# A change to a kernel

A Trainium2 kernel in Tile for eight cores. Each change is traced through the code before it is run; then its result is given, and at the end why.

## The inputs

From the reference program:

~~~python
kernel_name = 'mk_adj_ffn_d1_adj_r2_cd444f'
~~~

The reference program's inputs, by name, type and shape, before any split over the cores:

~~~text
x: bfloat16 [128, 128, 128]
adj: bfloat16 [128, 128, 128]
L0_gnn_W: bfloat16 [128, 128]
L0_gnn_b: bfloat16 [128]
L0_gnn_alpha: bfloat16 [1]
L0_ffn_gamma: bfloat16 [128]
L0_ffn_beta: bfloat16 [128]
L0_ffn_Wr: bfloat16 [128, 8]
L0_ffn_br: bfloat16 [8]
L0_ffn_W1: bfloat16 [8, 128, 256]
L0_ffn_b1: bfloat16 [8, 256]
L0_ffn_W2: bfloat16 [8, 256, 128]
L0_ffn_b2: bfloat16 [8, 128]
~~~

## The kernel

This version passes the check below. Lines that stand in the diff are not repeated here, as marked.

~~~python
# ... lines 1 to 3 stand in the diff
F32 = mybir.dt.float32
BF16 = mybir.dt.bfloat16
ALU = mybir.AluOpType
ACTF = mybir.ActivationFunctionType
ENG = mybir.EngineType
N_CORES = 8
NB = 16
P = 128
E = 8
NU = 2 * E
# ... lines 14 to 52 stand in the diff
            g.xb = t("xb", [P, B, P], F32)
            g.hs = t("hs", [P, B, P], BF16)
            g.x1 = t("x1", [P, B, P], F32)
            g.y = t("y", [P, B, P], BF16)
# ... lines 57 to 66 stand in the diff
                setattr(g, n, t(n, [P, B, E], F32))
            g.wv = t("wv", [P, B, E], BF16)
            gs.append(g)
        def load_a(g, eng):
# ... lines 71 to 76 stand in the diff
        gam = const.tile([P, 1], BF16, name="gam")
        bet = const.tile([P, 1], BF16, name="bet")
        wr = const.tile([P, E], BF16, name="wr")
        br = const.tile([1, E], BF16, name="br")
        b2 = const.tile([E, P], BF16, name="b2")
        b1r = const.tile([E, 2 * P], BF16, name="b1r")
        w1 = const.tile([P, E, 2 * P], BF16, name="w1")
# ... lines 84 to 108 stand in the diff
        ones1 = const.tile([1, P], BF16, name="ones1")
# ... lines 110 to 115 stand in the diff
        wrg = const.tile([P, E], F32, name="wrg")
        wr_hi = const.tile([P, E], BF16, name="wr_hi")
        wr_lo = const.tile([P, E], BF16, name="wr_lo")
        brb = const.tile([P, E], F32, name="brb")
        b1c = const.tile([P, E, 2], F32, name="b1c")
# ... lines 121 to 290 stand in the diff
        def send(g):
            for arm in tc.SwitchCoreId([ENG.Pool], n=128):
# ... lines 293 to 299 stand in the diff
                rank, root = root_of(arm)
                if rank == 0:
                    total = 0
                    cc.wait_entry_barrier(synchronizes=[recv[g.i][:]])
# ... lines 304 to 389 stand in the diff
~~~

## The check

Each version is built for the chip and then run in the instruction-level simulator with its race detector on. The run must end, and the outputs must be finite and agree with the reference within bounds. A version can fail by a data race, a semaphore race, a deadlock, NaN or inf, wrong values, a read of memory that it has not written, or a refusal by the build. The simulator fills memory that was never written with NaN and refuses most reads of bytes that still belong to an earlier tile. Tile gives a tile its slot at its first write; tiles of one tag take their slots in the order in which the code first writes them, while other ready work may be reordered; a deadlock over slots is found when the kernel is built.

## Change 1, to the kernel above

~~~diff
--- before.py
+++ after.py
@@ -1,3 +1,4 @@
+from contextlib import ExitStack
 from concourse import bass, mybir
 from concourse.kernels.custom_comms.operand import get_peer_info
 from concourse.libnrt import PhysicalAddress, logical_to_physical_core_id
@@ -14,39 +15,115 @@
 LN_EPS = 1e-5
 FFN_EPS = 1e-5
 ALPHA_MIN = 1e-10
-GROUPS = ((0, 4), (4, 4), (8, 4), (12, 4))
+GROUPS = ((0, 2), (2, 4), (6, 4), (10, 4), (14, 2))
 NG = len(GROUPS)
-HW_LAG = 3
-DOWN_LAG = 6
+T_FIRST = 10.5
+STEP = {2: 0.45, 4: 0.68}
+SLOTS = {"s": 3, "h": 3, "y": 2, "hg": 20, "hw": 10}
+LAT = {"pe": 0.2, "act": 0.19, "dve": 0.17, "pool": 0.1, "sp": 1.9, "ext": 0.0}
+SAME = {"pe": 0.0, "act": 0.06, "dve": 0.13, "pool": 0.1, "sp": 0.0}
 def input_shard_spec():
     chip = ("core_a", "core_b", "hbm")
     return {"x": (chip, None, None), "adj": (chip, None, None)}
+class Task:
+    def __init__(self, engs, fn, deps=(), due=None, alloc=None, free=(), at=0.0):
+        self.engs = engs
+        self.fn, self.deps, self.due = fn, [d for d in deps if d is not None], due
+        self.alloc, self.free, self.at = alloc, free, at
+        self.eng = self.end = None
+        self.succ = []
+def plan(tasks):
+    for t in tasks:
+        for d in t.deps:
+            d.succ.append(t)
+    seen = {}
+    def due(t):
+        if t in seen:
+            return seen[t]
+        best = t.due if t.due is not None else 1e9
+        for u in t.succ:
+            cost = min(u.engs.values())
+            best = min(best, due(u) - 1.5 * (cost + 0.2))
+        seen[t] = best
+        return best
+    for t in tasks:
+        due(t)
+    left = {t: len(t.deps) for t in tasks}
+    pend = [t for t in tasks if not t.deps]
+    slots = dict(SLOTS)
+    freed = []
+    busy = {e: 0.0 for e in ("pe", "act", "dve", "pool", "sp")}
+    order, now = [], 0.0
+    n_left = len(tasks)
+    def ready_at(t, eng):
+        r = t.at
+        for d in t.deps:
+            r = max(r, d.end + (SAME[eng] if d.eng == eng else LAT[d.eng]))
+        return r
+    while n_left:
+        for f in [f for f in freed if f[0] <= now]:
+            slots[f[1]] += 1
+            freed.remove(f)
+        for eng in busy:
+            if busy[eng] > now:
+                continue
+            cand = [t for t in pend if eng in t.engs and ready_at(t, eng) <= now
+                    and (t.alloc is None or slots[t.alloc] > 0)]
+            if not cand:
+                continue
+            first = [t for t in cand if next(iter(t.engs)) == eng]
+            pool = first
+            if not first:
+                other = [t for t in cand if busy[next(iter(t.engs))] > now + 0.05]
+                pool = sorted(other, key=lambda t: seen[t])[1:] if eng == "pool" else other
+            if not pool:
+                continue
+            t = min(pool, key=lambda t: seen[t])
+            pend.remove(t)
+            t.eng, t.end = eng, now + t.engs[eng]
+            busy[eng] = t.end
+            if t.alloc:
+                slots[t.alloc] -= 1
+            for p in t.free:
+                freed.append((t.end + 0.2, p))
+            order.append(t)
+            n_left -= 1
+            for u in t.succ:
+                left[u] -= 1
+                if not left[u]:
+                    pend.append(u)
+        now += 0.02
+        assert now < 500.0
+    return order
 def kernel(tc, ins, outs):
     nc = tc.nc
     out = outs[0]
     x, adj = ins["x"], ins["adj"]
-    from contextlib import ExitStack
     with ExitStack() as es:
         const = es.enter_context(tc.sbuf_pool(name="const", bufs=1))
         grp = es.enter_context(tc.sbuf_pool(name="grp", bufs=1))
-        hgp = es.enter_context(tc.sbuf_pool(name="hgp", bufs=14))
-        hwp = es.enter_context(tc.sbuf_pool(name="hwp", bufs=8))
-        ps_s = es.enter_context(tc.psum_pool(name="ps_s", bufs=3))
-        ps_h = es.enter_context(tc.psum_pool(name="ps_h", bufs=3))
-        ps_y = es.enter_context(tc.psum_pool(name="ps_y", bufs=2))
-        recv = [grp.tile([P, N_CORES - 1, B, P], BF16, name=f"recv{gi}") for gi, (b0, B) in enumerate(GROUPS)]
+        hgp = es.enter_context(tc.sbuf_pool(name="hgp", bufs=SLOTS["hg"]))
+        hwp = es.enter_context(tc.sbuf_pool(name="hwp", bufs=SLOTS["hw"]))
+        ps_s = es.enter_context(tc.psum_pool(name="ps_s", bufs=SLOTS["s"]))
+        ps_h = es.enter_context(tc.psum_pool(name="ps_h", bufs=SLOTS["h"]))
+        ps_y = es.enter_context(tc.psum_pool(name="ps_y", bufs=SLOTS["y"]))
+        recv = [grp.tile([P, N_CORES - 1, B // 2, 2 * P], BF16, name=f"recv{gi}") for gi, (b0, B) in enumerate(GROUPS)]
         cc = es.enter_context(tc.collective(replica_groups=[list(range(8))], shared_outs=[r[:] for r in recv], sems=NG))
         es.enter_context(tc.manual_schedule(engines={ENG.PE, ENG.Activation, ENG.DVE, ENG.Pool, ENG.SP}))
         class G:
             pass
         gs = []
+        first_due = T_FIRST
         for gi, (b0, B) in enumerate(GROUPS):
             g = G()
-            g.i, g.b0, g.B, g.T = gi, b0, B, B * P
+            g.i, g.b0, g.B, g.R, g.T = gi, b0, B, B // 2, B * P
+            g.due0, g.step = first_due, STEP[B]
+            first_due += NU * g.step
             def t(name, shape, dt, gi=gi):
                 return grp.tile(shape, dt, name=f"{name}{gi}")
             g.a = t("a", [P, B, P], BF16)
             g.x = t("x", [P, B, P], BF16)
+            g.xp = t("xp", [P, g.R, 2, P], BF16)
             g.at = t("at", [P, B, P], BF16)
             g.us = t("us", [P, B, P], BF16)
             g.dg = t("dg", [P, B, P], BF16)
@@ -57,10 +134,12 @@
             g.yT = t("yT", [P, B * P], BF16)
             g.wT8 = t("wT8", [E, B * P], BF16)
             g.wB = t("wB", [P, E, B * P], BF16)
-            g.xo = t("xo", [P, B, P], BF16)
-            for n in ("deg", "adeg", "q", "rs", "d", "nm", "sm", "df", "cv", "var", "sm2", "df2", "cv2", "var2", "rs2",
+            g.xo = t("xo", [P, g.R, 2, P], BF16)
+            for n in ("adeg", "q", "rs", "d", "nm", "sm", "df", "cv", "var", "sm2", "df2", "cv2", "var2", "rs2",
                       "nm2", "hsum"):
                 setattr(g, n, t(n, [P, B], F32))
+            g.dcp = t("dcp", [P, 2 * B], F32)
+            g.deg = t("deg", [P, 2 * B], F32)
             g.st = t("st", [P, B, 6], F32)
             g.st2 = t("st2", [P, B, 6], F32)
             for n in ("lg", "mx", "z", "th", "mk"):
@@ -71,6 +150,9 @@
             eng.dma_start(out=g.a[:], in_=adj[g.b0:g.b0 + g.B].rearrange("b n m -> n b m"))
         def load_x(g, eng):
             eng.dma_start(out=g.x[:], in_=x[g.b0:g.b0 + g.B].rearrange("b n f -> n b f"))
+        def load_xp(g, eng):
+            eng.dma_start(out=g.xp[:].rearrange("p r j f -> p r (j f)"),
+                          in_=x[g.b0:g.b0 + g.B].flatten().rearrange("(r q k) -> q r k", q=P, k=2 * P))
         w_raw = const.tile([P, P], BF16, name="w_raw")
         bbc = const.tile([P, P], BF16, name="bbc")
         al = const.tile([P, 1], BF16, name="al")
@@ -84,25 +166,31 @@
         w2 = const.tile([P, E, 2, P], BF16, name="w2")
         load_a(gs[0], nc.sync)
         load_x(gs[0], nc.scalar)
-        nc.scalar.dma_start(out=al[:], in_=ins["L0_gnn_alpha"][:].partition_broadcast(P))
-        nc.scalar.dma_start(out=w_raw[:], in_=ins["L0_gnn_W"][:, :])
+        nc.sync.dma_start(out=al[:], in_=ins["L0_gnn_alpha"][:].partition_broadcast(P))
+        nc.sync.dma_start(out=w_raw[:], in_=ins["L0_gnn_W"][:, :])
         nc.sync.dma_start(out=gam[:], in_=ins["L0_ffn_gamma"][:].unsqueeze(1))
-        nc.sync.dma_start(out=w1[:], in_=ins["L0_ffn_W1"][:, :, :].rearrange("e d h -> d e h"))
+        load_xp(gs[0], nc.sync)
         load_a(gs[1], nc.sync)
         load_x(gs[1], nc.sync)
+        nc.sync.dma_start(out=w1[:], in_=ins["L0_ffn_W1"][:, :, :].rearrange("e d h -> d e h"))
+        load_a(gs[2], nc.sync)
+        load_x(gs[2], nc.sync)
         nc.sync.dma_start(out=w2[:], in_=ins["L0_ffn_W2"][:, :, :].rearrange("e (h c) d -> h e c d", c=2))
-        for g in gs[2:]:
+        load_xp(gs[1], nc.sync)
+        load_xp(gs[2], nc.sync)
+        for g in gs[3:]:
             load_a(g, nc.sync)
             load_x(g, nc.sync)
+            load_xp(g, nc.sync)
         ident = const.tile([P, P], BF16, name="ident")
         nc.gpsimd.memset(ident[:], 1.0)
         nc.gpsimd.affine_select(out=ident[:], in_=ident[:], compare_op=ALU.is_equal, fill=0.0,
                                 base=0, pattern=[[-1, P]], channel_multiplier=1)
         mhalf = const.tile([P, NB], F32, name="mhalf")
         nc.gpsimd.memset(mhalf[:], -0.5)
-        nc.gpsimd.dma_start(out=bbc[:], in_=ins["L0_gnn_b"][:].partition_broadcast(P))
         nc.gpsimd.dma_start(out=bet[:], in_=ins["L0_ffn_beta"][:].unsqueeze(1))
         nc.gpsimd.dma_start(out=wr[:], in_=ins["L0_ffn_Wr"][:, :])
+        nc.gpsimd.dma_start(out=bbc[:], in_=ins["L0_gnn_b"][:].partition_broadcast(P))
         nc.gpsimd.dma_start(out=b1r[:], in_=ins["L0_ffn_b1"][:, :])
         nc.gpsimd.dma_start(out=br[:], in_=ins["L0_ffn_br"][:].unsqueeze(0))
         nc.gpsimd.dma_start(out=b2[:], in_=ins["L0_ffn_b2"][:, :])
@@ -110,6 +198,8 @@
         nc.vector.memset(ones1[:], 1.0)
         onec = const.tile([P, 1], BF16, name="onec")
         nc.vector.memset(onec[:], 1.0)
+        warm = const.tile([P, 1], F32, name="warm")
+        nc.scalar.activation(out=warm[:], in_=onec[:], func=ACTF.Gelu)
         alf = const.tile([P, 1], F32, name="alf")
         gamf = const.tile([P, 1], F32, name="gamf")
         wT = const.tile([P, P], BF16, name="wT")
@@ -121,170 +211,218 @@
         w1g = const.tile([P, E, 2, P], BF16, name="w1g")
         b2h = const.tile([E, P], BF16, name="b2h")
         w2h = const.tile([P, E, 2, P], BF16, name="w2h")
-        def a0(g):
-            g.at_ps = ps_s.tile([P, g.B, P], BF16, name="at_ps", tag="s")
-            for b in range(g.B):
-                nc.tensor.transpose(g.at_ps[:, b, :], g.a[:, b, :], ident[:])
-            for b in range(g.B):
-                nc.vector.bn_stats(out=g.st[:, b, :], in_=g.x[:, b, :])
-        def a1(g):
-            nc.scalar.copy(out=g.at[:], in_=g.at_ps[:])
-            stats(g.st, g.sm, g.df, g.cv, g.var)
-            nc.vector.tensor_scalar(out=g.var[:], in0=g.var[:], scalar1=1.0 / P, scalar2=LN_EPS, op0=ALU.mult, op1=ALU.add)
-        def a2(g):
-            g.deg_ps = ps_s.tile([P, g.B], F32, name="deg_ps", tag="s")
-            for b in range(g.B):
-                nc.tensor.matmul(g.deg_ps[:, b:b + 1], lhsT=g.at[:, b, :], rhs=onec[:], start=True, stop=True)
-            nc.gpsimd.tensor_tensor(out=g.xb[:], in0=g.x[:], in1=bbc[:].unsqueeze(1).to_broadcast([P, g.B, P]), op=ALU.add)
-        def a3(g):
-            nc.vector.tensor_copy(out=g.df[:], in_=g.deg_ps[:])
-            nc.vector.scalar_tensor_tensor(out=g.deg[:], in0=g.df[:], scalar=0.0, in1=g.df[:],
-                                           op0=ALU.is_equal, op1=ALU.add)
-            nc.vector.tensor_mul(out=g.q[:], in0=g.var[:], in1=g.deg[:])
-            nc.vector.tensor_scalar(out=g.adeg[:], in0=g.deg[:], scalar1=alf[:], scalar2=None, op0=ALU.mult)
-        def a4(g):
-            nc.gpsimd.tensor_tensor(out=g.rs[:], in0=g.q[:], in1=mhalf[:, :g.B], op=ALU.pow)
-            nc.gpsimd.affine_select(out=g.dg[:], in_=g.adeg[:].unsqueeze(2).to_broadcast([P, g.B, P]),
-                                    compare_op=ALU.is_equal, fill=0.0, base=0, pattern=[[0, g.B], [-1, P]],
-                                    channel_multiplier=1)
-        def a5(g):
-            nc.vector.scalar_tensor_tensor(out=g.nm[:], in0=g.sm[:], scalar=-0.5, in1=g.rs[:], op0=ALU.mult, op1=ALU.mult)
-        def a6(g, eng):
-            for b in range(g.B):
-                eng.tensor_scalar(out=g.us[:, b, :], in0=g.x[:, b, :], scalar1=g.rs[:, b:b + 1],
-                                  scalar2=g.nm[:, b:b + 1], op0=ALU.mult, op1=ALU.add)
-            nc.gpsimd.tensor_tensor(out=g.d[:], in0=g.deg[:], in1=mhalf[:, :g.B], op=ALU.pow)
-        def stats(st, sm, df, cv, var):
-            nc.vector.tensor_sub(out=df[:], in0=st[:, :, 1], in1=st[:, :, 4])
-            nc.vector.tensor_add(out=cv[:], in0=st[:, :, 2], in1=st[:, :, 5])
-            nc.vector.tensor_add(out=sm[:], in0=st[:, :, 1], in1=st[:, :, 4])
-            nc.vector.scalar_tensor_tensor(out=df[:], in0=df[:], scalar=32.0, in1=df[:], op0=ALU.mult, op1=ALU.mult)
-            nc.vector.tensor_add(out=var[:], in0=df[:], in1=cv[:])
-        def b0_(g):
-            g.h_ps = ps_s.tile([P, g.B, P], F32, name="h_ps", tag="s")
-            for b in range(g.B):
-                nc.tensor.matmul(g.h_ps[:, b, :], lhsT=g.us[:, b, :], rhs=g.at[:, b, :], start=True, stop=False)
-                nc.tensor.matmul(g.h_ps[:, b, :], lhsT=g.us[:, b, :], rhs=g.dg[:, b, :], start=False, stop=True)
-        def b1_(g):
-            nc.scalar.copy(out=g.hs[:], in_=g.h_ps[:])
-        def b2_(g):
-            g.o_ps = ps_s.tile([P, g.B, P], F32, name="o_ps", tag="s")
-            for b in range(g.B):
-                nc.tensor.matmul(g.o_ps[:, b, :], lhsT=g.hs[:, b, :], rhs=wT[:], start=True, stop=True)
-        def b3_(g):
-            for b in range(g.B):
-                nc.vector.scalar_tensor_tensor(out=g.x1[:, b, :], in0=g.o_ps[:, b, :], scalar=g.d[:, b:b + 1],
-                                               in1=g.xb[:, b, :], op0=ALU.mult, op1=ALU.add)
-        def b4_(g):
-            for b in range(g.B):
-                nc.vector.bn_stats(out=g.st2[:, b, :], in_=g.x1[:, b, :])
-            stats(g.st2, g.sm2, g.df2, g.cv2, g.var2)
-            nc.vector.tensor_scalar(out=g.var2[:], in0=g.var2[:], scalar1=(1.0 + FFN_EPS) / P,
-                                    scalar2=LN_EPS * FFN_EPS, op0=ALU.mult, op1=ALU.add)
-        def b5_(g):
-            nc.gpsimd.tensor_tensor(out=g.rs2[:], in0=g.var2[:], in1=mhalf[:, :g.B], op=ALU.pow)
-        def b6_(g):
-            nc.vector.scalar_tensor_tensor(out=g.nm2[:], in0=g.sm2[:], scalar=-0.5, in1=g.rs2[:],
-                                           op0=ALU.mult, op1=ALU.mult)
-            for b in range(g.B):
-                nc.vector.tensor_scalar(out=g.y[:, b, :], in0=g.x1[:, b, :], scalar1=g.rs2[:, b:b + 1],
-                                        scalar2=g.nm2[:, b:b + 1], op0=ALU.mult, op1=ALU.add)
-        def b7_(g):
-            g.yt_ps = ps_s.tile([P, g.B, P], BF16, name="yt_ps", tag="s")
-            for b in range(g.B):
-                nc.tensor.transpose(g.yt_ps[:, b, :], g.y[:, b, :], ident[:])
-        def b8_(g):
-            nc.scalar.copy(out=g.yT[:].rearrange("p (b n) -> p b n", b=g.B), in_=g.yt_ps[:])
-        def b9_(g):
-            g.l_ps = ps_s.tile([P, g.B, E], F32, name="l_ps", tag="s")
-            for b in range(g.B):
-                nc.tensor.matmul(g.l_ps[:, b, :], lhsT=g.yT[:, b * P:(b + 1) * P], rhs=wr_hi[:], start=True, stop=False)
-                nc.tensor.matmul(g.l_ps[:, b, :], lhsT=g.yT[:, b * P:(b + 1) * P], rhs=wr_lo[:], start=False, stop=True)
-        def b10_(g):
-            nc.vector.tensor_tensor(out=g.lg[:], in0=g.l_ps[:], in1=brb[:].unsqueeze(1).to_broadcast([P, g.B, E]), op=ALU.add)
-            for b in range(g.B):
-                nc.vector.max(out=g.mx[:, b, :], in_=g.lg[:, b, :])
-            nc.vector.tensor_add(out=g.hsum[:], in0=g.mx[:, :, 0], in1=g.mx[:, :, 1])
-            nc.vector.scalar_tensor_tensor(out=g.z[:], in0=g.lg[:], scalar=2.0,
-                                           in1=g.hsum[:].unsqueeze(2).to_broadcast([P, g.B, E]),
-                                           op0=ALU.mult, op1=ALU.subtract)
-            nc.vector.tensor_tensor(out=g.mk[:], in0=g.lg[:], in1=g.mx[:, :, 1:2].to_broadcast([P, g.B, E]), op=ALU.is_ge)
-        def b11_(g):
-            nc.scalar.activation(out=g.th[:], in_=g.z[:], func=ACTF.Tanh, scale=0.5)
-        def b12_(g):
-            nc.vector.scalar_tensor_tensor(out=g.wv[:], in0=g.th[:], scalar=1.0, in1=g.mk[:], op0=ALU.add, op1=ALU.mult)
-        def b13_(g):
-            g.w_ps = ps_s.tile([E, g.B, P], BF16, name="w_ps", tag="s")
-            for b in range(g.B):
-                nc.tensor.transpose(g.w_ps[:, b, :], g.wv[:, b, :], ident[:])
-        def b14_(g):
-            nc.scalar.copy(out=g.wT8[:].rearrange("e (b n) -> e b n", b=g.B), in_=g.w_ps[:])
-        def b15_(g):
-            for e in range(E):
-                nc.sync.dma_start(out=g.wB[:, e, :], in_=g.wT8[e:e + 1, :].unsqueeze(1).to_broadcast([1, P, g.T]))
-        def c_first():
-            nc.vector.tensor_scalar(out=alf[:], in0=al[:], scalar1=ALPHA_MIN, scalar2=None, op0=ALU.max)
-        def c_wt():
-            wt_ps = ps_s.tile([P, P], BF16, name="wt_ps", tag="s")
-            nc.tensor.transpose(wt_ps[:], w_raw[:], ident[:])
-            nc.scalar.copy(out=wT[:], in_=wt_ps[:])
-        def c_router():
-            nc.vector.tensor_copy(out=gamf[:], in_=gam[:])
-            nc.vector.tensor_scalar(out=wrg[:], in0=wr[:], scalar1=gamf[:], scalar2=None, op0=ALU.mult)
-            nc.vector.tensor_copy(out=wr_hi[:], in_=wrg[:])
-            nc.vector.tensor_sub(out=wr_lo[:], in0=wrg[:], in1=wr_hi[:])
-        def c_w1(k):
-            nc.scalar.activation(out=w1g[:, 4 * k:4 * k + 4, :, :],
-                                 in_=w1[:, 4 * k:4 * k + 4, :].rearrange("p e (h c) -> p e c h", c=2),
-                                 func=ACTF.Copy, scale=gamf[:])
-        def c_bias_pe():
-            b1_ps = ps_s.tile([P, E, 2], F32, name="b1_ps", tag="s")
+        tasks = []
+        eng_of = {"pe": nc.tensor, "act": nc.scalar, "dve": nc.vector, "pool": nc.gpsimd, "sp": nc.sync}
+        def add(engs, fn, *deps, **kw):
+            t = Task(engs, fn, deps, **kw)
+            tasks.append(t)
+            return t
+        def evac(eng, out_ap, in_ap):
+            if eng is nc.scalar:
+                eng.copy(out=out_ap, in_=in_ap)
+            else:
+                eng.tensor_copy(out=out_ap, in_=in_ap)
+        V = {"dve": 0.075}
+        t_alf = add(V, lambda e: e.tensor_scalar(out=alf[:], in0=al[:], scalar1=ALPHA_MIN, scalar2=None, op0=ALU.max),
+                    at=3.9)
+        box = {}
+        def f(e):
+            box["wt"] = ps_s.tile([P, P], BF16, name="wt_ps", tag="s")
+            e.transpose(box["wt"][:], w_raw[:], ident[:])
+        t_wt = add({"pe": 0.11}, f, at=4.2, alloc="s")
+        t_wT = add({"act": 0.25, "dve": 0.2}, lambda e: evac(e, wT[:], box["wt"][:]), t_wt, free=("s",))
+        t_gam = add(V, lambda e: e.tensor_copy(out=gamf[:], in_=gam[:]), at=4.6)
+        t_wrg = add({"dve": 0.13}, lambda e: e.tensor_scalar(out=wrg[:], in0=wr[:], scalar1=gamf[:], scalar2=None,
+                                                            op0=ALU.mult), t_gam, at=6.0)
+        t_hi = add(V, lambda e: e.tensor_copy(out=wr_hi[:], in_=wrg[:]), t_wrg)
+        t_lo = add(V, lambda e: e.tensor_sub(out=wr_lo[:], in0=wrg[:], in1=wr_hi[:]), t_hi)
+        t_w1g = []
+        for k in range(4):
+            t_w1g.append(add({"act": 0.62}, lambda e, k=k: e.activation(
+                out=w1g[:, 2 * k:2 * k + 2, :, :], in_=w1[:, 2 * k:2 * k + 2, :].rearrange("p e (h c) -> p e c h", c=2),
+                func=ACTF.Copy, scale=gamf[:]), t_gam, at=7.0, due=T_FIRST - 0.3 + 1.5 * k))
+        def f(e):
+            b1_ps = box["b1"] = ps_s.tile([P, E, 2], F32, name="b1_ps", tag="s")
             for c in range(2):
-                nc.tensor.matmul(b1_ps[:, :, c], lhsT=b1r[:, c::2], rhs=ident[0:E, 0:E], start=(c == 0), stop=False,
-                                 skip_group_check=True)
+                e.matmul(b1_ps[:, :, c], lhsT=b1r[:, c::2], rhs=ident[0:E, 0:E], start=(c == 0), stop=False,
+                         skip_group_check=True)
             for k in range(NU):
-                e, c = k // 2, k % 2
-                nc.tensor.matmul(b1_ps[:, e, c:c + 1], lhsT=w1[:, e, c::2], rhs=bet[:], start=False, stop=True,
-                                 skip_group_check=True)
-            nc.vector.tensor_copy(out=b1c[:], in_=b1_ps[:])
-            brb_ps = ps_s.tile([P, E], F32, name="brb_ps", tag="s")
-            nc.tensor.matmul(brb_ps[:], lhsT=bet[:].to_broadcast([P, P]), rhs=wr[:], start=True, stop=False)
-            nc.tensor.matmul(brb_ps[:], lhsT=ones1[:], rhs=br[:], start=False, stop=True)
-            nc.vector.tensor_copy(out=brb[:], in_=brb_ps[:])
-        def c_half():
-            nc.vector.tensor_scalar(out=w2h[:], in0=w2[:], scalar1=0.5, scalar2=None, op0=ALU.mult)
-            nc.vector.tensor_scalar(out=b2h[:], in0=b2[:], scalar1=0.5, scalar2=None, op0=ALU.mult)
-        hgs, hws = {}, {}
-        def up(s):
-            g, u = gs[s // NU], s % NU
-            e, c = u // 2, u % 2
-            h_ps = ps_h.tile([P, g.T], F32, name="h_ps", tag="h")
-            nc.tensor.matmul(h_ps[:], lhsT=w1g[:, e, c, :], rhs=g.yT[:], start=True, stop=True)
-            hg = hgp.tile([P, g.T], BF16, name="hg", tag="hg")
-            nc.scalar.activation(out=hg[:], in_=h_ps[:], func=ACTF.Gelu, bias=b1c[:, e, c:c + 1])
-            hgs[s] = hg
-        def weigh(s):
-            g, u = gs[s // NU], s % NU
-            hw = hwp.tile([P, g.T], BF16, name="hw", tag="hw")
-            eng = nc.gpsimd if u % 5 == 2 and g.i else nc.vector
-            eng.tensor_tensor(out=hw[:], in0=hgs.pop(s)[:], in1=g.wB[:, u // 2, :], op=ALU.mult)
-            hws[s] = hw
-        def down(s):
-            g, u = gs[s // NU], s % NU
-            e, c = u // 2, u % 2
-            if u == 0:
+                e.matmul(b1_ps[:, k // 2, k % 2:k % 2 + 1], lhsT=w1[:, k // 2, k % 2::2], rhs=bet[:], start=False,
+                         stop=True, skip_group_check=True)
+        t_b1 = add({"pe": 0.8}, f, at=7.5, alloc="s")
+        t_b1c = add({"dve": 0.09}, lambda e: e.tensor_copy(out=b1c[:], in_=box["b1"][:]), t_b1, free=("s",))
+        def f(e):
+            brb_ps = box["br"] = ps_s.tile([P, E], F32, name="brb_ps", tag="s")
+            e.matmul(brb_ps[:], lhsT=bet[:].to_broadcast([P, P]), rhs=wr[:], start=True, stop=False)
+            e.matmul(brb_ps[:], lhsT=ones1[:], rhs=br[:], start=False, stop=True)
+        t_br = add({"pe": 0.15}, f, at=8.0, alloc="s")
+        t_brb = add({"dve": 0.09}, lambda e: e.tensor_copy(out=brb[:], in_=box["br"][:]), t_br, free=("s",))
+        t_w2h = add({"dve": 0.6}, lambda e: e.tensor_scalar(out=w2h[:], in0=w2[:], scalar1=0.5, scalar2=None, op0=ALU.mult),
+                    at=10.0, due=T_FIRST + 2)
+        t_b2h = add({"dve": 0.1}, lambda e: e.tensor_scalar(out=b2h[:], in0=b2[:], scalar1=0.5, scalar2=None, op0=ALU.mult),
+                    at=9.0, due=T_FIRST + 2)
+        def stats(st, sm, df, cv, var, scale, bias, deps):
+            a = add(V, lambda e: e.tensor_sub(out=df[:], in0=st[:, :, 1], in1=st[:, :, 4]), *deps)
+            b = add(V, lambda e: e.tensor_add(out=cv[:], in0=st[:, :, 2], in1=st[:, :, 5]), *deps)
+            c = add(V, lambda e: e.scalar_tensor_tensor(out=df[:], in0=df[:], scalar=32.0, in1=df[:], op0=ALU.mult,
+                                                        op1=ALU.mult), a)
+            m = add(V, lambda e: e.tensor_add(out=sm[:], in0=st[:, :, 1], in1=st[:, :, 4]), *deps)
+            d = add(V, lambda e: e.tensor_add(out=var[:], in0=df[:], in1=cv[:]), b, c)
+            v = add(V, lambda e: e.tensor_scalar(out=var[:], in0=var[:], scalar1=scale, scalar2=bias, op0=ALU.mult,
+                                                 op1=ALU.add), d)
+            return m, v
+        def stage1(g, ta, tx, txp):
+            B, R = g.B, g.R
+            k = B / 4.0
+            cold = 0.107 if g.i == 0 else 0.068
+            def f(e):
+                g.at_ps = ps_s.tile([P, B, P], BF16, name="at_ps", tag="s")
+                for b in range(B):
+                    e.transpose(g.at_ps[:, b, :], g.a[:, b, :], ident[:])
+            t_at = add({"pe": B * cold}, f, at=ta, alloc="s")
+            t_ate = add({"act": 0.05 + 0.43 * k, "dve": 0.06 + 0.27 * k}, lambda e: evac(e, g.at[:], g.at_ps[:]), t_at,
+                        free=("s",))
+            def f(e):
+                g.deg_ps = ps_s.tile([P, 2 * B], F32, name="deg_ps", tag="s")
+                for b in range(B):
+                    e.matmul(g.deg_ps[:, b:b + 1], lhsT=g.at[:, b, :], rhs=onec[:], start=True, stop=True)
+                for b in range(B):
+                    e.matmul(g.deg_ps[:, B + b:B + b + 1], lhsT=g.at[:, b - b % 2:b - b % 2 + 2, b % 2::2], rhs=onec[:],
+                             start=True, stop=True)
+            t_dg = add({"pe": 0.05 * B}, f, t_ate, alloc="s")
+            t_dc = add({"dve": 0.085}, lambda e: e.tensor_copy(out=g.dcp[:], in_=g.deg_ps[:]), t_dg, free=("s",))
+            t_deg = add(V, lambda e: e.scalar_tensor_tensor(out=g.deg[:], in0=g.dcp[:], scalar=0.0, in1=g.dcp[:],
+                                                            op0=ALU.is_equal, op1=ALU.add), t_dc)
+            t_bn = [add({"dve": 0.2}, lambda e, b=b: e.bn_stats(out=g.st[:, b, :], in_=g.x[:, b, :]), at=tx)
+                    for b in range(B)]
+            t_m, t_v = stats(g.st, g.sm, g.df, g.cv, g.var, 1.0 / P, LN_EPS, t_bn)
+            t_q = add(V, lambda e: e.tensor_mul(out=g.q[:], in0=g.var[:], in1=g.deg[:, :B]), t_deg, t_v)
+            t_ad = add({"dve": 0.13}, lambda e: e.tensor_scalar(out=g.adeg[:], in0=g.deg[:, :B], scalar1=alf[:],
+                                                                scalar2=None, op0=ALU.mult), t_deg, t_alf)
+            t_rs = add({"pool": 0.34 + 0.16 * B}, lambda e: e.tensor_tensor(out=g.rs[:], in0=g.q[:], in1=mhalf[:, :B],
+                                                                           op=ALU.pow), t_q)
+            t_dia = add({"pool": 0.15 + 0.11 * B}, lambda e: e.affine_select(
+                out=g.dg[:], in_=g.adeg[:].unsqueeze(2).to_broadcast([P, B, P]), compare_op=ALU.is_equal, fill=0.0, base=0,
+                pattern=[[0, B], [-1, P]], channel_multiplier=1), t_ad)
+            t_d = add({"pool": 0.34 + 0.16 * B}, lambda e: e.tensor_tensor(out=g.d[:], in0=g.deg[:, B:], in1=mhalf[:, :B],
+                                                                          op=ALU.pow), t_deg)
+            t_xb = add({"pool": 0.27 * B}, lambda e: e.tensor_tensor(
+                out=g.xb[:], in0=g.xp[:].rearrange("p r j f -> p (r j) f"),
+                in1=bbc[:].unsqueeze(1).to_broadcast([P, B, P]), op=ALU.add), at=max(txp, 6.5))
+            t_nm = add(V, lambda e: e.scalar_tensor_tensor(out=g.nm[:], in0=g.sm[:], scalar=-0.5, in1=g.rs[:],
+                                                           op0=ALU.mult, op1=ALU.mult), t_rs, t_m)
+            us_eng = {"dve": 0.223} if g.i == 0 else {"pool": 0.42, "dve": 0.223}
+            t_us = [add(us_eng, lambda e, b=b: e.tensor_scalar(
+                out=g.us[:, b, :], in0=g.x[:, b, :], scalar1=g.rs[:, b:b + 1], scalar2=g.nm[:, b:b + 1], op0=ALU.mult,
+                op1=ALU.add), t_nm) for b in range(B)]
+            def f(e):
+                g.h_ps = ps_s.tile([P, B, 2, 64], F32, name="h_ps", tag="s")
+                for b in range(B):
+                    e.matmul(g.h_ps[:, b], lhsT=g.us[:, b, :], rhs=g.at[:, b, :].rearrange("p (m j) -> p j m", j=2),
+                             start=True, stop=False)
+                    e.matmul(g.h_ps[:, b], lhsT=g.us[:, b, :], rhs=g.dg[:, b, :].rearrange("p (m j) -> p j m", j=2),
+                             start=False, stop=True)
+            t_h = add({"pe": 2 * B * cold}, f, t_dia, t_ate, *t_us, alloc="s")
+            t_hs = add({"act": 0.05 + 0.43 * k, "dve": 0.06 + 0.54 * k}, lambda e: evac(
+                e, g.hs[:], g.h_ps[:].rearrange("p b j m -> p b (j m)")), t_h, free=("s",))
+            def f(e):
+                g.o_ps = ps_s.tile([P, B, P], F32, name="o_ps", tag="s")
+                for b in range(B):
+                    r, j = b // 2, b % 2
+                    e.matmul(g.o_ps[:, b, :], lhsT=g.hs[:, 2 * r:2 * r + 2, 64 * j:64 * j + 64], rhs=wT[:], start=True,
+                             stop=True)
+            t_o = add({"pe": B * cold}, f, t_hs, t_wT, alloc="s")
+            t_x1 = [add({"dve": 0.263}, lambda e, b=b: e.scalar_tensor_tensor(
+                out=g.x1[:, b, :], in0=g.o_ps[:, b, :], scalar=g.d[:, b:b + 1], in1=g.xb[:, b, :], op0=ALU.mult,
+                op1=ALU.add), t_o, t_xb, t_d, free=("s",) if b == B - 1 else ()) for b in range(B)]
+            for p, q in zip(t_x1, t_x1[1:]):
+                q.deps.append(p)
+            t_bn2 = [add({"dve": 0.2}, lambda e, b=b: e.bn_stats(out=g.st2[:, b, :], in_=g.x1[:, b, :]), t_x1[b])
+                     for b in range(B)]
+            t_m2, t_v2 = stats(g.st2, g.sm2, g.df2, g.cv2, g.var2, (1.0 + FFN_EPS) / P, LN_EPS * FFN_EPS, t_bn2)
+            t_rs2 = add({"pool": 0.34 + 0.16 * B}, lambda e: e.tensor_tensor(out=g.rs2[:], in0=g.var2[:],
+                                                                            in1=mhalf[:, :B], op=ALU.pow), t_v2)
+            t_nm2 = add(V, lambda e: e.scalar_tensor_tensor(out=g.nm2[:], in0=g.sm2[:], scalar=-0.5, in1=g.rs2[:],
+                                                            op0=ALU.mult, op1=ALU.mult), t_rs2, t_m2)
+            t_y = [add({"dve": 0.256}, lambda e, b=b: e.tensor_scalar(
+                out=g.y[:, b, :], in0=g.x1[:, b, :], scalar1=g.rs2[:, b:b + 1], scalar2=g.nm2[:, b:b + 1], op0=ALU.mult,
+                op1=ALU.add), t_nm2) for b in range(B)]
+            def f(e):
+                g.yt_ps = ps_s.tile([P, B, P], BF16, name="yt_ps", tag="s")
+                for b in range(B):
+                    e.transpose(g.yt_ps[:, b, :], g.y[:, b, :], ident[:])
+            t_yt = add({"pe": B * cold}, f, *t_y, alloc="s")
+            g.t_yT = add({"act": 0.05 + 0.43 * k, "dve": 0.06 + 0.27 * k}, lambda e: evac(
+                e, g.yT[:].rearrange("p (b n) -> p b n", b=B), g.yt_ps[:]), t_yt, free=("s",), due=g.due0 - 0.3)
+            def f(e):
+                g.l_ps = ps_s.tile([P, B, E], F32, name="l_ps", tag="s")
+                for b in range(B):
+                    e.matmul(g.l_ps[:, b, :], lhsT=g.yT[:, b * P:(b + 1) * P], rhs=wr_hi[:], start=True, stop=False)
+                    e.matmul(g.l_ps[:, b, :], lhsT=g.yT[:, b * P:(b + 1) * P], rhs=wr_lo[:], start=False, stop=True)
+            t_l = add({"pe": 0.06 * B}, f, g.t_yT, t_lo, alloc="s")
+            t_lg = add({"dve": 0.1}, lambda e: e.tensor_tensor(
+                out=g.lg[:], in0=g.l_ps[:], in1=brb[:].unsqueeze(1).to_broadcast([P, B, E]), op=ALU.add), t_l, t_brb,
+                free=("s",))
+            t_mx = [add(V, lambda e, b=b: e.max(out=g.mx[:, b, :], in_=g.lg[:, b, :]), t_lg) for b in range(B)]
+            t_hsum = add(V, lambda e: e.tensor_add(out=g.hsum[:], in0=g.mx[:, :, 0], in1=g.mx[:, :, 1]), *t_mx)
+            t_z = add({"dve": 0.1}, lambda e: e.scalar_tensor_tensor(
+                out=g.z[:], in0=g.lg[:], scalar=2.0, in1=g.hsum[:].unsqueeze(2).to_broadcast([P, B, E]), op0=ALU.mult,
+                op1=ALU.subtract), t_hsum)
+            t_mk = add({"dve": 0.1}, lambda e: e.tensor_tensor(
+                out=g.mk[:], in0=g.lg[:], in1=g.mx[:, :, 1:2].to_broadcast([P, B, E]), op=ALU.is_ge), *t_mx)
+            t_th = add({"act": 0.15}, lambda e: e.activation(out=g.th[:], in_=g.z[:], func=ACTF.Tanh, scale=0.5), t_z)
+            t_wv = add({"dve": 0.1}, lambda e: e.scalar_tensor_tensor(out=g.wv[:], in0=g.th[:], scalar=1.0, in1=g.mk[:],
+                                                                      op0=ALU.add, op1=ALU.mult), t_th, t_mk)
+            def f(e):
+                g.w_ps = ps_s.tile([E, B, P], BF16, name="w_ps", tag="s")
+                for b in range(B):
+                    e.transpose(g.w_ps[:, b, :], g.wv[:, b, :], ident[:])
+            t_wt8 = add({"pe": B * cold}, f, t_wv, alloc="s")
+            g.t_w8 = add({"act": 0.05 + 0.43 * k, "dve": 0.06 + 0.27 * k}, lambda e: evac(
+                e, g.wT8[:].rearrange("e (b n) -> e b n", b=B), g.w_ps[:]), t_wt8, free=("s",))
+            g.t_wB = [add({"sp": 0.56}, lambda e, i=i: e.dma_start(
+                out=g.wB[:, i, :], in_=g.wT8[i:i + 1, :].unsqueeze(1).to_broadcast([1, P, g.T])), g.t_w8,
+                due=g.due0 + 2 * i * g.step - 1.5) for i in range(E)]
+        def unit(g, u, prev):
+            e_, c = u // 2, u % 2
+            due = g.due0 + g.step * u
+            k = g.T / 512.0
+            o = {}
+            def f(e):
+                o["h"] = ps_h.tile([P, g.T], F32, name="h_ps", tag="h")
+                e.matmul(o["h"][:], lhsT=w1g[:, e_, c, :], rhs=g.yT[:], start=True, stop=True)
+            t_up = add({"pe": 0.27 * k}, f, g.t_yT, t_w1g[e_ // 2], alloc="h", due=due + 0.4)
+            def f(e):
+                o["hg"] = hgp.tile([P, g.T], BF16, name="hg", tag="hg")
+                e.activation(out=o["hg"][:], in_=o["h"][:], func=ACTF.Gelu, bias=b1c[:, e_, c:c + 1])
+            t_g = add({"act": 0.145 + 0.427 * k}, f, t_up, t_b1c, alloc="hg", free=("h",), due=due + 1.0)
+            def f(e):
+                o["hw"] = hwp.tile([P, g.T], BF16, name="hw", tag="hw")
+                e.tensor_tensor(out=o["hw"][:], in0=o["hg"][:], in1=g.wB[:, e_, :], op=ALU.mult)
+            t_w = add({"dve": 0.06 + 0.27 * k, "pool": 0.05 + 1.06 * k}, f, t_g, g.t_wB[e_], alloc="hw", free=("hg",),
+                      due=due + 2.0)
+            def f(e):
+                for b in range(g.B):
+                    e.matmul(g.y_ps[:, b, :], lhsT=o["hw"][:, b * P:(b + 1) * P], rhs=w2h[:, e_, c, :], start=False,
+                             stop=(u == NU - 1), skip_group_check=True)
+            return add({"pe": 0.27 * k}, f, t_w, t_w2h, prev, free=("hw",), due=due + 2.6)
+        def moe(g):
+            def f(e):
                 g.y_ps = ps_y.tile([P, g.B, P], F32, name="y_ps", tag="y")
                 for b in range(g.B):
-                    nc.tensor.matmul(g.y_ps[:, b, :], lhsT=g.wT8[:, b * P:(b + 1) * P], rhs=b2h[:], start=(b == 0),
-                                     stop=False, skip_group_check=True)
-            hw = hws.pop(s)
-            for b in range(g.B):
-                nc.tensor.matmul(g.y_ps[:, b, :], lhsT=hw[:, b * P:(b + 1) * P], rhs=w2h[:, e, c, :], start=False,
-                                 stop=(u == NU - 1), skip_group_check=True)
-            if u == NU - 1:
-                nc.vector.tensor_tensor(out=g.xo[:], in0=g.y_ps[:], in1=g.x1[:], op=ALU.add)
-        def out_view(rank, g):
-            return out[rank * NB + g.b0:rank * NB + g.b0 + g.B].rearrange("b n f -> n b f")
+                    e.matmul(g.y_ps[:, b, :], lhsT=g.wT8[:, b * P:(b + 1) * P], rhs=b2h[:], start=(b == 0),
+                             stop=False, skip_group_check=True)
+            t = add({"pe": 0.068 * g.B}, f, g.t_w8, t_b2h, alloc="y", due=g.due0 + 1.5)
+            for u in range(NU):
+                t = unit(g, u, t)
+            t_xo = add({"dve": 0.06 + 0.135 * g.B}, lambda e: e.tensor_tensor(
+                out=g.xo[:].rearrange("p r j f -> p (r j) f"), in0=g.y_ps[:], in1=g.x1[:], op=ALU.add), t, free=("y",),
+                due=g.due0 + g.step * NU + 3)
+            t_s = add({"pool": 0.3}, lambda e: send(g), t_xo, due=g.due0 + g.step * NU + 8)
+            add({"sp": 0.6}, lambda e: drain(g), t_s, at=0.0, due=g.due0 + g.step * NU + 14)
+        def out_view(r0, r1, g):
+            v = out[r0 * NB:r1 * NB].rearrange("(k b) n f -> k b n f", b=NB)[:, g.b0:g.b0 + g.B]
+            return v.rearrange("k (r c) (m j) f -> k r (c m) (j f)", c=2, j=2).rearrange("k r q z -> q k r z")
         def root_of(arm):
             rank = arm.logical % 8
             return rank, PhysicalAddress.from_phys(logical_to_physical_core_id(arm.logical - rank, arm.pa.node_id))
@@ -293,7 +431,8 @@
                 rank, root = root_of(arm)
                 if rank:
                     peer = get_peer_info(arm.pa, root)
-                    cc.remote_dma(recv[g.i][:, rank - 1], g.xo[:], remote_sem=cc.sems[g.i], pid=peer.peer_pid,
+                    cc.remote_dma(recv[g.i][:, rank - 1], g.xo[:].rearrange("p r j f -> p r (j f)"),
+                                  remote_sem=cc.sems[g.i], pid=peer.peer_pid,
                                   routing_id=peer.peer_routing_id, dma_engine_mask=peer.peer_dma_mask)
         def drain(g):
             for arm in tc.SwitchCoreId([ENG.Pool, ENG.SP], n=128):
@@ -304,86 +443,13 @@
                     for r in range(1, 8):
                         src = PhysicalAddress.from_phys(logical_to_physical_core_id(arm.logical + r, arm.pa.node_id))
                         total += bin(get_peer_info(src, root).peer_dma_mask).count("1")
-                    nc.sync.dma_start(out=out_view(0, g), in_=g.xo[:])
+                    nc.sync.dma_start(out=out_view(0, 1, g)[:, 0], in_=g.xo[:].rearrange("p r j f -> p r (j f)"))
                     cc.wait_inc(cc.sems[g.i], total, acquire=[recv[g.i][:]])
-                    for r in range(1, 8):
-                        nc.sync.dma_start(out=out_view(r, g), in_=recv[g.i][:, r - 1])
-        g0, g1 = gs[0], gs[1]
-        nc.vector.tensor_reduce(out=g0.df[:], in_=g0.a[:], axis=mybir.AxisListType.X, op=ALU.add)
-        nc.vector.scalar_tensor_tensor(out=g0.deg[:], in0=g0.df[:], scalar=0.0, in1=g0.df[:], op0=ALU.is_equal, op1=ALU.add)
-        a0(g0)
-        a1(g0)
-        nc.vector.tensor_mul(out=g0.q[:], in0=g0.var[:], in1=g0.deg[:])
-        c_first()
-        nc.vector.tensor_scalar(out=g0.adeg[:], in0=g0.deg[:], scalar1=alf[:], scalar2=None, op0=ALU.mult)
-        a4(g0)
-        c_wt()
-        c_router()
-        a5(g0)
-        a6(g0, nc.vector)
-        nc.gpsimd.tensor_tensor(out=g0.xb[:], in0=g0.x[:], in1=bbc[:].unsqueeze(1).to_broadcast([P, g0.B, P]), op=ALU.add)
-        b0_(g0)
-        b1_(g0)
-        a0(g1)
-        b2_(g0)
-        c_w1(0)
-        b3_(g0)
-        b4_(g0)
-        b5_(g0)
-        a1(g1)
-        a2(g1)
-        c_bias_pe()
-        c_w1(1)
-        b6_(g0)
-        a3(g1)
-        b7_(g0)
-        b8_(g0)
-        a4(g1)
-        b9_(g0)
-        def A(g):
-            return [lambda: a0(g), lambda: a1(g), lambda: a2(g), lambda: a3(g), lambda: a4(g), None, lambda: a5(g),
-                    lambda: a6(g, nc.gpsimd)]
-        def Bs(g):
-            return [f and (lambda f=f: f(g)) for f in
-                    (b0_, b1_, b2_, b3_, b4_, b5_, None, b6_, b7_, b8_, b9_, b10_, b11_, b12_, b13_, b14_, b15_)]
-        n_steps = NG * NU
-        fill = {}
-        def put(s, fs):
-            for k, f in enumerate(fs):
-                if f is not None:
-                    fill.setdefault(s + k, []).append(f)
-        put(0, [lambda: b10_(g0), lambda: b11_(g0), lambda: (b12_(g0), c_half()), lambda: b13_(g0), lambda: b14_(g0),
-                lambda: b15_(g0)])
-        put(0, [lambda: a5(g1), lambda: a6(g1, nc.gpsimd)])
-        for gi in range(1, NG):
-            put((gi - 1) * NU + (3 if gi == 1 else -1), Bs(gs[gi]) if gi > 1 else Bs(gs[gi])[:13])
-            if gi == 1:
-                tail_b = Bs(gs[gi])[13:]
-                for k, f in enumerate(tail_b):
-                    fill.setdefault(min(3 + 13 + k, 15 + k // 2), []).append(f)
-            if gi + 1 < NG:
-                put((gi - 1) * NU + (6 if gi == 1 else 5), A(gs[gi + 1]))
-        for gi in range(NG):
-            fill.setdefault((gi + 1) * NU + DOWN_LAG + 1, []).append(lambda g=gs[gi]: send(g))
-            if gi < NG - 1:
-                fill.setdefault((gi + 1) * NU + DOWN_LAG + 8, []).append(lambda g=gs[gi]: drain(g))
-        nw = nd = 0
-        for s in range(n_steps + DOWN_LAG + 2):
-            if s < n_steps:
-                up(s)
-            wt = s - HW_LAG + 1
-            if s < NU:
-                wt = min(wt, 2 * (s - 8))
-            while nw < min(wt, n_steps):
-                weigh(nw)
-                nw += 1
-            for f in fill.pop(s, ()):
-                f()
-            dt = min(s - DOWN_LAG + 1, nw - 2 if s < n_steps else nw)
-            while nd < min(dt, n_steps):
-                down(nd)
-                nd += 1
-        for s in sorted(fill):
-            for f in fill[s]:
-                f()
-        drain(gs[-1])
+                    nc.sync.dma_start(out=out_view(1, 8, g), in_=recv[g.i][:])
+        loads = ((2.6, 3.0, 5.5), (6.0, 6.8, 11.0), (9.0, 9.6, 12.0), (13.0, 13.5, 14.0), (15.0, 15.0, 15.0))
+        for g, ts in zip(gs, loads):
+            stage1(g, *ts)
+        for g in gs:
+            moe(g)
+        for t in plan(tasks):
+            t.fn(eng_of[t.eng])
~~~

### Trace

1. The diff, in order.
- `ExitStack` import moves to the top. `GROUPS` becomes five groups of 2, 4, 4, 4, 2 batches, so `NG` = 5.
- New `Task` and `plan` order the work in Python. `SLOTS` sets the bufs: s 3, h 3, y 2, hg 20, hw 10.
- `recv` becomes `[P, 7, B/2, 256]`; new `xp`, four-dimensional `xo`, `dcp` and `deg` of 2B columns.
- The load queues change and `load_xp` is added; `warm` gets a Gelu.
- The a/b stages become tasks. Nodes change layout at `h_ps`, `o_ps` and the second half of `deg_ps`.
- `unit` and `moe` replace up/weigh/down. `out_view`, `send` and `drain` use the pair layout.

2. Batches: 0..1, 2..5, 6..9, 10..13, 14..15 cover 16, all even. Five semaphores come from `sems=NG`, and both remote_dma and `wait_inc` use `cc.sems[g.i]` with i 0..4. The index fits.

3. Which node does each partition of `xp` hold? The flat size is B·16384; `(r q k)` with q=128, k=256 gives r = B/2. Element (q,r,j,f) is flat r·32768+q·256+j·128+f. With q = 64c+m this is batch 2r+c, node 2m+j. The inner 256 elements match `(j f)` on the SBUF side. For B=2, r=1 and both batches sit in one row set.

4. Does the matmul output land in the same layout? `h_ps` is `[P,B,2,64]` F32, 2048 bytes for B=4, one bank. Its rhs `"p (m j) -> p j m"` puts node 2m+j at column 64j+m, and `dg` takes the same view. `o_ps[:, b]` with b=2r+j uses `g.hs[:, 2 * r:2 * r + 2, 64 * j:64 * j + 64]`, whose 128 columns are (c,m) = q. For b=3: r=1, j=1, batches 2 and 3, odd nodes. `xb[:,3]` is `xp` r=1, j=1. They match.

5. Does the row factor `d` follow? `deg_ps[:, B+b]` uses `g.at[:, b - b % 2:b - b % 2 + 2, b % 2::2]`. For b=3 this is batches 2..3, odd nodes, the same order. `g.d` reads `g.deg[:, B:]`, while `q` and `adeg` read `[:, :B]` in natural order, as `us` and `dg` need. The copy and the zero fix cover all 2B columns, so no column is unwritten.

6. Are the has_written bits safe? The Trainium skill's PSUM page says that a `first_mm` clears bits over the bank and keeps data. In `h_ps` the pair for b finishes before b+1 starts on in-order matmuls. `deg_ps` has only single matmuls. `y_ps` starts only at b==0 of the bias matmul, and the `prev` chain puts every unit after it. `b1_ps` starts once, at c==0. Each sum survives.

7. Could a task be emitted before its producer? `plan` appends a successor to `pend` only when every dep has been placed. Reads against deps: `t_adeg` role `t_ad` has `t_alf`; `t_h` has diagonal, at and all us; `t_o` has hs and wT; `t_x1` has o, xb, d; `t_nm` has rs and sm; `t_l` has lo, which follows hi; `t_lg` has brb; `t_mk` has all mx; `t_up` has yT and `t_w1g[e_ // 2]`, whose slices are 2k..2k+1; `t_g` has b1c; `t_w` has wB[e_]; the down matmul has w2h; the bias matmul has b2h and w8. In `stats`, `c` rewrites df after `a` and `d` follows `c` and `b`. The appended x1 edges are added before `plan` builds `succ`. Every RAW pair is covered; input loads are emitted beforehand.

8. Do closures pick up the wrong object? Loop lambdas bind `b=b`, `k=k`, `i=i`. Each `f` object is handed to `add` before rebinding. `unit` makes a fresh `o` and `stage1` gets `g` by argument. No late binding is left.

9. Can slots deadlock? A task with `alloc` is placed only when its count is positive, and the count returns only after the freeing reader has been placed. Readers: at_ps, wt, b1, br, deg, hs, yt, l, w have one each; o_ps is freed at the last of the chained x1 tasks; hg by the multiply, hw by the down matmuls, y by xo. So some earlier tile's last reader precedes each reuse in emitted order. First trip: `wt` at 4.2 and group 0's `at_ps` at 2.6 hold two of three; both evacuations need no slot.

10. Can the planner itself stall at `now < 500.0`? An l_ps waits for brb, which itself needs an s slot. `t_br` is available at 8.0 with a due that precedes every lg use, and group 0 reaches l_ps only later, so brb goes first. Ten hw tiles can wait for w2h at 10.0, which needs no slot. A middle trip, unit 8 of group 1: its hw is picked by due, after group 0's; `[1:]` on Pool leaves the most urgent for DVE. The last group's y needs one of two y slots, freed by earlier xo. The exact simulated order cannot be fully computed here, but no cycle shows.

11. Engines and memories. Pool gets only SBUF operands: xb, us, hw, pow and select. Evacuations from PSUM go to ACT or DVE. PSUM writes by PE are F32, or BF16 for transposes with even runs. The lhsT of `[P,2,64]` has 128 columns through later dims; the Trainium skill says dim 0 alone sets partitions and later dims are steps along it, which holds. One matmul output stays within 512 columns.

12. Space. PSUM: 3+3+2 = 8 banks, exactly full. SBUF: recv 28 KiB, group tiles about 92 KiB, hg 20 and hw 10 KiB, weights about 18 KiB, small tiles about 7 KiB; near 175 KiB against 208.

13. Output. `out_view` splits ranks k, batches (r c), nodes (m j). c has stride 16384 = 64·256, so (c m) merges; j with stride 128 merges with f. The permuted shape for ranks 1..7 is `[128,7,R,256]`, equal to `recv`. Rank 0 uses `[:, 0]` with `[128,R,256]`. Rank r writes `recv[:, r-1]` and k = r-1 starts at out row r·16.

14. Are the remote data ordered with the read? `wait_inc(cc.sems[g.i], total, acquire=[recv[g.i][:]])` stands before the merged DMA, and `total` still sums the seven masks. Peers wait for nothing in rank 0's drains, so interleaved drains only delay rank 0. Each send follows xo, each drain its send.

15. Forecast: a pass. The riskiest new access is the pair-layout read in `o_ps` against `xb` and `d`, closed by the matching slices `2 * r:2 * r + 2, 64 * j:64 * j + 64` and `b % 2::2`. Remaining doubt lies in the planner's exact order and the builder's acceptance of the new views.

Verdict before the run: it passes the check (chance of passing: 77 in 100).

### Result

The version was refused by the build.

~~~text
AssertionError: matmul: the stationary operand (lhsT) lowers to [[256, 128], [128, 2], [1, 64]], which must be a [K, M] pattern with exactly one free dimension (got 3 dims including the partition dim); slice or rearrange lhsT so its free dims merge (the compiler back end: "RHS AP can only have one free dimension")
~~~

## Trying a fix

The message refuses a stationary operand `[[256, 128], [128, 2], [1, 64]]`. A partition row of 256 elements is `g.hs` in a two-batch group, and the two free dims are those of `g.hs[:, 2 * r:2 * r + 2, 64 * j:64 * j + 64]` in the `o_ps` matmul, which the change brought in. The step from one batch to the next is 128, but a run covers 64 elements at step 1, so 64 * 1 is not 128 and the dims cannot merge. Step 11 looked only at partitions. The similar slice of `g.at` in `deg_ps` merges, since 64 * 2 = 128. A repair can place (c, m) contiguously for each (r, j). The `h_ps` matmul can do this through its output view: row 2r+j, half c, column m. The evacuation then stays one plain copy, where permuting there would need r, j, c and m apart.

~~~diff
--- before.py
+++ after.py
@@ -319,7 +319,8 @@
                 g.h_ps = ps_s.tile([P, B, 2, 64], F32, name="h_ps", tag="s")
                 for b in range(B):
-                    e.matmul(g.h_ps[:, b], lhsT=g.us[:, b, :], rhs=g.at[:, b, :].rearrange("p (m j) -> p j m", j=2),
+                    r2, c = b - b % 2, b % 2
+                    e.matmul(g.h_ps[:, r2:r2 + 2, c, :], lhsT=g.us[:, b, :], rhs=g.at[:, b, :].rearrange("p (m j) -> p j m", j=2),
                              start=True, stop=False)
-                    e.matmul(g.h_ps[:, b], lhsT=g.us[:, b, :], rhs=g.dg[:, b, :].rearrange("p (m j) -> p j m", j=2),
+                    e.matmul(g.h_ps[:, r2:r2 + 2, c, :], lhsT=g.us[:, b, :], rhs=g.dg[:, b, :].rearrange("p (m j) -> p j m", j=2),
                              start=False, stop=True)
             t_h = add({"pe": 2 * B * cold}, f, t_dia, t_ate, *t_us, alloc="s")
@@ -329,6 +330,5 @@
                 g.o_ps = ps_s.tile([P, B, P], F32, name="o_ps", tag="s")
                 for b in range(B):
-                    r, j = b // 2, b % 2
-                    e.matmul(g.o_ps[:, b, :], lhsT=g.hs[:, 2 * r:2 * r + 2, 64 * j:64 * j + 64], rhs=wT[:], start=True,
+                    e.matmul(g.o_ps[:, b, :], lhsT=g.hs[:, b, :], rhs=wT[:], start=True,
                              stop=True)
             t_o = add({"pe": B * cold}, f, t_hs, t_wT, alloc="s")
~~~

`g.hs[:, b, :]` is one run of 128, and its row b = 2r+j now holds (c, m), the order of `xb`, `d` and `xo`. Each accumulating pair still ends before the next start in its bank, and the outputs are disjoint. Tile sizes stay as they were. The new risk is the output with two separate free dims, of shape `[P, 2, 64]` like its rhs. Faults in the later output views or the planner's order may still be hidden, so a pass is likely but not sure. Chance of passing: 77 in 100.

The patched version was refused by the build.

~~~text
ValueError: Unable to balance aps with more than 3 dims for APs out and recv1_116 with shapes [128, 7, 2, 256] and [128, 14, 1, 256]; aps [[256, 128], [262144, 7], [32768, 2], [1, 256]] and [[3584, 128], [256, 14], [1, 1], [1, 256]]
Generated at kernel.py:448
ant_traceback:   File "test.py", line 543, in test_kernel
_ret = kernel(tc, ins, outs)
File "kernel.py", line 455, in kernel
t.fn(eng_of[t.eng])
File "kernel.py", line 422, in <lambda>
add({"sp": 0.6}, lambda e: drain(g), t_s, at=0.0, due=g.due0 + g.step * NU + 14)
File "kernel.py", line 448, in drain
nc.sync.dma_start(out=out_view(1, 8, g), in_=recv[g.i][:])
[cut]
~~~

### A second try, on top of the first

The first fault is gone: the build now passes the matmuls and reaches `drain`. Another that it hid shows, in `nc.sync.dma_start(out=out_view(1, 8, g), in_=recv[g.i][:])`, which the change put in place of a DMA per rank. The name `recv1_116` is group 1, where B = 4 and R = 2. The output has 128 rows at step 256, 7 ranks at 262144 (NB * 16384), 2 row sets at 32768 and runs of 256. Since 2 * 32768 is not 262144, ranks and row sets stay apart: four dims, over the limit of 3. On the `recv` side 7 * 2 merge into 14. Group 0, with R = 1, drops a dim. A repair can fix one dim per DMA. Looping over the R row sets keeps the seven ranks together, with at most two DMAs instead of seven. Rank 0's output has no rank dim and fits.

~~~diff
--- before.py
+++ after.py
@@ -446,5 +446,6 @@
                     nc.sync.dma_start(out=out_view(0, 1, g)[:, 0], in_=g.xo[:].rearrange("p r j f -> p r (j f)"))
                     cc.wait_inc(cc.sems[g.i], total, acquire=[recv[g.i][:]])
-                    nc.sync.dma_start(out=out_view(1, 8, g), in_=recv[g.i][:])
+                    for rs in range(g.R):
+                        nc.sync.dma_start(out=out_view(1, 8, g)[:, :, rs], in_=recv[g.i][:, :, rs])
         loads = ((2.6, 3.0, 5.5), (6.0, 6.8, 11.0), (9.0, 9.6, 12.0), (13.0, 13.5, 14.0), (15.0, 15.0, 15.0))
         for g, ts in zip(gs, loads):
~~~

Each DMA now has shape `[128, 7, 256]` on both sides: steps 256, 262144, 1 against 3584, 512, 1 in group 1. The row sets cover `recv` once, and every read follows `wait_inc` with its acquire. Groups 2 and 3 have group 1's shape, group 4 has group 0's. No tile grows. What remains untested is the run itself: values in the pair layout, has_written bits under the strided `h_ps` output, and races. Chance of passing: 80 in 100.

The patched version passed the check.

The pass confirms both cures for the check: `lhsT` is one run of 128 and each output DMA has three dims. The patched version was not run on a chip. It gives up the single DMA of ranks 1 to 7 in the four-batch groups and adds no wait. No run tested the hunks of the first try one by one. "Step 11 looked only at partitions" is false: it also counted "128 columns".

## Why change 1 failed

Two build limits decide the case, and both come from the messages: a stationary operand has exactly one free dimension after merging, and the two sides of a DMA must balance within three dims. Before the change `lhsT=g.hs[:, b, :]` was one contiguous run. The old drain fixed the rank in each output DMA, which left only nodes, batches and features.

On a chip. The build refuses this version, so no program exists and nothing reaches a chip.

The trace in hindsight. Step 11 went wrong: "The lhsT of `[P,2,64]` has 128 columns through later dims; the Trainium skill says dim 0 alone sets partitions and later dims are steps along it, which holds." The page's rule decides which partitions an operand touches, not how many free dimensions a stationary operand may have. Step 4 worked out the same slice, but only for node order. The strides were never reduced. Step 15 then called this access "closed by the matching slices", although it is the one that the build refused: matching node order does not make the free dims merge.

Step 13 missed the second fault. It compared the shapes, "`[128,7,R,256]`, equal to `recv`", and merged (c m) and (j f), but did not count the dims left once ranks and row sets stay apart. Equal shapes do not make a DMA that the build can balance.

Step 9 says that `wt` at 4.2 and group 0's `at_ps` at 2.6 "hold two of three". By the planner's own costs the `at_ps` slot is back at about 3.5, before `wt` is placed, so they do not hold slots together. This has no part in either refusal.

Step 14 comes to a true conclusion but leaves the mechanism unsaid. `wait_inc` itself executes nothing here. The DMAs out of `recv` wait for the count because they are later reads of a buffer in `acquire=`.

To carry over. When a change passes a matmul a sliced multi-dimensional lhsT, write its free [step, count] pairs and check that the outer step equals the inner step times the inner count, so that they merge into one free dimension. Reduce both sides of each new DMA in the same way, at the largest group, and count the dims that remain.
